# A change to a kernel

A Trainium2 kernel in raw Bass. Each change is traced through the code before it is run; then its result is given, and at the end why.

## The inputs

From the reference program:

~~~python
kernel_name = 'mk_lm_tower_d1_tok_ids2048_r4_551424'
~~~

The reference program's inputs, by name, type and shape:

~~~text
x: int32 [4, 512]
L0_tok_W: float32 [32000, 512]
L0_tok_delta_values: float32 [32768]
L0_tok_token_indices: int32 [64]
L0_attn_norm_w: float32 [512]
L0_attn_in_proj_w: float32 [6448, 512]
L0_attn_conv_w: float32 [3072, 4]
L0_attn_conv_b: float32 [3072]
L0_attn_dt_bias: float32 [48]
L0_attn_A_log: float32 [48]
L0_attn_D_param: float32 [48]
L0_attn_inner_norm_w: float32 [3072]
L0_attn_out_proj_w: float32 [512, 3072]
L0_attn_conv_state: float32 [1, 3072, 3]
L0_attn_ssm_state: float32 [1, 48, 128, 64]
L0_ffn_w1: float32 [2048, 512]
L0_ffn_g1: float32 [512]
L0_ffn_w2: float32 [2048, 512]
L0_ffn_g2: float32 [512]
L0_ffn_w3: float32 [512, 2048]
L0_ffn_g3: float32 [2048]
~~~

## The kernel

This version passes the check below. Parts that the changes do not touch are left out, as marked.

~~~python
from contextlib import ExitStack
import numpy as np
import concourse.bass as bass
from concourse import mybir
F32 = mybir.dt.float32
F32R = mybir.dt.float32r
BF16 = mybir.dt.bfloat16
I32 = mybir.dt.int32
I16 = mybir.dt.int16
ALU = mybir.AluOpType
ACT = mybir.ActivationFunctionType
AX = mybir.AxisListType
P = 128
VOCAB, DIM, TRAINED = 32000, 512, 64
BATCH, SEQ = 4, 512
TOKENS = BATCH * SEQ
TILES = TOKENS // P
KT = DIM // P
HEADS, HEAD, STATE, TAPS = 48, 64, 128, 4
INNER = HEADS * HEAD
GH = 4
GC = GH * HEAD
GROUPS = HEADS // GH
GT = GC // P
CHUNKS = SEQ // P
SLOTS = BATCH * CHUNKS
HIDDEN = 2048
HT = HIDDEN // P
EPS_NORM, EPS_RMS, EPS_BIT = 1e-5, 1e-5, 1e-8
MAGIC = 12582912.0
OFFSET = 17280.0
RSQRT_GUESS = 1597463007.0
WCOLS = 2048
def newton_rsqrt(eng, sem, count, y, v, t, steps=3):
    def link(ins):
        nonlocal count
        count += 1
        ins.then_inc(sem, 1)
        eng.wait_ge(sem, count)
# ... lines 40 to 46 left out
def embed(nc, d, k):
    with ExitStack() as ctx:
        def sb(name, shape, dt=F32):
            return ctx.enter_context(nc.sbuf_tensor(name, shape, dt))
        def sem(name):
            return ctx.enter_context(nc.semaphore(name))
# ... lines 53 to 75 left out
        p_delta = [ctx.enter_context(nc.psum_tensor(f"p_delta{i}", [P, DIM], F32)) for i in range(4)]
        p_xt = [ctx.enter_context(nc.psum_tensor(f"p_xt{i}", [P, KT, P], F32)) for i in range(4)]
# ... lines 78 to 88 left out
        QT = TILES // 4
# ... lines 90 to 99 left out
            def chunk(n):
                if n >= 2:
                    sp.wait_ge(w_summed, n - 1)
                sp.dma_start(w_raw[:, n % 2, :], d["w_ffn"][n]).then_inc(w_loaded[n % 2], 16)
# ... lines 104 to 112 left out
        @block.gpsimd
        def _(pool):
            pool.wait_ge(ids_ready, 1)
            for t in range(TILES):
                pool.indirect_dma_start(out=h0[:, t, :], out_offset=None, in_=d["W"],
                                        in_offset=bass.IndirectOffsetOnAxis(ap=row_id[:, t:t + 1], axis=0)
                                        ).then_inc(gathered[t // QT], 16)
            for t in range(TILES):
                pool.wait_ge(x1_ready, t + 1)
                if t >= 2:
                    pool.wait_ge(resid_stored[t % 2], 16 * (t // 2))
                pool.tensor_tensor(resid[:, t % 2, :], h0[:, t, :], x1[:, t % 4, :], ALU.add
                                   ).then_inc(resid_ready, 1)
        @block.scalar
# ... lines 127 to 129 left out
            def sizes(n):
                act.wait_ge(w_loaded[n % 2], 16 * (n // 2 + 1))
                act.activation(w_raw[:, n % 2, :], w_raw[:, n % 2, :], ACT.Abs,
                               accum_out=k["w_sum"][:, n:n + 1]).then_inc(w_summed, 1)
            def normalised(t):
                if t >= 4:
                    act.wait_ge(xs_ready, t - 3)
                    act.wait_ge(resid_ready, t - 3)
                act.activation(x1[:, t % 4, :], h0[:, t, :], ACT.Identity, scale=root[:, 0, t:t + 1],
                               bias=shift[:, t:t + 1]).then_inc(x1_ready, 1)
# ... lines 140 to 173 left out
            def link(ins):
                nonlocal n
                n += 1
                ins.then_inc(chain, 1)
                dve.wait_ge(chain, n)
            def wrapped(f, wrap, ints):
                link(dve.tensor_copy(f, ints))
                link(dve.tensor_scalar(wrap, f, 0.0, float(VOCAB), ALU.is_lt, ALU.mult))
                link(dve.tensor_tensor(f, f, wrap, ALU.add))
# ... lines 183 to 231 left out
def decays(nc, d, k):
    with ExitStack() as ctx:
        def sb(name, shape, dt=F32):
            return ctx.enter_context(nc.sbuf_tensor(name, shape, dt))
        def sem(name):
            return ctx.enter_context(nc.semaphore(name))
        TC = TILES * HEADS
# ... lines 239 to 253 left out
        p_proj = [ctx.enter_context(nc.psum_tensor(f"p_bcd{i}", [P, SEQ], F32)) for i in range(2)]
        p_cb = ctx.enter_context(nc.psum_tensor("p_cb", [P, 4, P], F32))
        p_bt = ctx.enter_context(nc.psum_tensor("p_bt", [P, 4, P], F32))
        p_mean = ctx.enter_context(nc.psum_tensor("p_mean", [P, 512], F32))
# ... lines 258 to 285 left out
        @block.gpsimd
        def _(pool):
            pool.memset(k["rows"][:, :].bitcast(F32), 0.0).then_inc(zeroed, 1)
            pool.memset(k["cols"][:, :].bitcast(F32), 0.0).then_inc(zeroed, 1)
            pool.memset(k["y_acc"][:, :], 0.0)
            pool.memset(k["one_col"][:, :], 1.0)
            pool.memset(k["acc"][:, :, :], 0.0)
        @block.tensor
        def _(pe):
            def project(n, b, j):
                if n >= 2:
                    pe.wait_ge(*bank_read[n - 2])
                i = 0
                for w, x in ((w_hi, k["x_hi"]), (w_hi, k["x_lo"]), (w_lo, k["x_hi"])):
                    for c in range(KT):
                        last = pe.matmul(p_proj[n % 2][:, :], w[:, c, j * P:(j + 1) * P],
                                         x[:, c, b * SEQ:(b + 1) * SEQ], start=(i == 0), stop=(i == 3 * KT - 1))
                        i += 1
                last.then_inc(proj_done, 1)
# ... lines 305 to 311 left out
            for b in range(BATCH):
# ... lines 313 to 318 left out
                pe.wait_ge(evicted_v, b + 1)
                for q in range(CHUNKS):
                    at = slice((b * CHUNKS + q) * P, (b * CHUNKS + q + 1) * P)
                    last = pe.matmul(p_cb[:, q, :], b_t[:, at], k["c_t"][:, at], start=True, stop=True)
                last.then_inc(cb_done, 1)
                for q in range(CHUNKS):
                    at = slice((b * CHUNKS + q) * P, (b * CHUNKS + q + 1) * P)
                    last = pe.transpose(p_bt[:, q, :], b_t[:, at], k["ident"][:, :])
                last.then_inc(bt_done, 1)
        @block.scalar
        def _(act):
# ... lines 330 to 345 left out
            for b in range(BATCH):
# ... lines 347 to 352 left out
                act.wait_ge(bt_done, b + 1)
                act.activation(k["b_tok"][:, b * CHUNKS:(b + 1) * CHUNKS, :], p_bt[:, :, :], ACT.Identity
                               ).then_inc(bt_copied, 1)
        @block.vector
        def _(dve):
# ... lines 358 to 382 left out
            def copy_c(b):
                dve.wait_ge(proj_done, BATCH + 2 * b + 2)
                dve.tensor_copy(k["c_t"][:, b * SEQ:(b + 1) * SEQ], p_proj[1][:, :]).then_inc(evicted_v, 1)
            def mask_cb(b):
                dve.wait_ge(cb_done, b + 1)
                dve.tensor_tensor(k["cb"][:, b * CHUNKS:(b + 1) * CHUNKS, :], p_cb[:, :, :],
                                  tri[:, :].unsqueeze(1).to_broadcast([P, CHUNKS, P]), ALU.mult
                                  ).then_inc(cb_masked, 1)
            dve.wait_ge(steps_v, 1)
# ... lines 392 to 399 left out
            dve.wait_ge(hi_ready, 1)
            dve.tensor_tensor(cum_lo[:, :], cum[:, :], cum_hi[:, :], ALU.subtract).then_inc(lo_ready, 1)
            for b in (2, 3):
                copy_c(b)
                mask_cb(b)
def count(per_group, g, local):
    return g * per_group + local
def mixer(nc, d, k):
    with ExitStack() as ctx:
        def sb(name, shape, dt=F32):
            return ctx.enter_context(nc.sbuf_tensor(name, shape, dt))
        def sem(name):
            return ctx.enter_context(nc.semaphore("mx_" + name))
        PIECE = WCOLS // 4
        stage = sb("stage", [P, 2, DIM])
        wi_hi = sb("wi_hi", [P, 2 * GT, KT, P], F32R)
        wi_lo = sb("wi_lo", [P, 2 * GT, KT, P], F32R)
        wo_hi = sb("wo_hi", [P, GT, DIM], F32R)
        wo_lo = sb("wo_lo", [P, GT, DIM], F32R)
        half = sb("half", [P, 12])
        params = sb("params", [P, 18])
        head_in = sb("head_in", [P, GT, TAPS - 1])
        inv_now = sb("inv_now", [P, 1])
        piece = sb("piece", [P, PIECE], BF16)
        conv = sb("conv", [P, 2, GT, SEQ])
        th_x = sb("th_x", [P, SEQ])
        z2 = sb("z2", [P, 2, GT, SEQ])
        x_tok = sb("x_tok", [P, 2, CHUNKS, GC])
        m_t = sb("m_t", [P, 2, GH, P])
        e_last = sb("e_last", [P, 2, GH])
        e_row = sb("e_row", [P, GH, P])
        c_dec = sb("c_dec", [P, GH, P])
        x_dec = sb("x_dec", [P, GH, HEAD])
        y = sb("y", [P, GT, P])
        h_first = sb("h_first", [P, GH, HEAD])
        h_next = sb("h_next", [P, GH, HEAD])
        h_dec = sb("h_dec", [P, GH, HEAD])
        sq = sb("sq", [P, GT, 2, P])
        gate = sb("gate", [P, GT, P])
        g_hi = sb("g_hi", [P, 2, GT, P], F32R)
        g_lo = sb("g_lo", [P, 2, GT, P], F32R)
        def bank(name, shape):
            return ctx.enter_context(nc.psum_tensor(name, shape, F32))
        p_proj = [bank(f"p_proj{i}", [P, SEQ]) for i in range(2)]
        p_d = bank("p_d", [P, GH, P])
        p_y = [bank(f"p_y{i}", [P, 512]) for i in range(2)]
        p_s = bank("p_s", [P, 512])
        p_xt = bank("p_xt", [P, CHUNKS, P])
        p_o = bank("p_o", [P, DIM])
        raw_in = [sem(f"raw_in{i}") for i in range(2)]
        par_in = sem("par_in")
        tanh_done, piece_done, piece_stored = sem("tanh"), sem("piece"), sem("pstored")
        rows_in, e_in = sem("rows_in"), sem("e_in")
        h_in = sem("h_in")
        w_hi_done, w_lo_done = sem("w_hi"), sem("w_lo")
        par_done = sem("par")
        tables_done = sem("tables")
        proj_done = sem("proj")
        tap_done = sem("tap")
        conv_done = sem("conv")
        xth_done, zth_done = sem("xth"), sem("zth")
        x_done, z_done = sem("x"), sem("z")
        xt_done, xtok_done = sem("xt"), sem("xtok")
        d_done, relu_done, e_done = sem("d"), sem("relu"), sem("e")
        m_done, cdec_done, elast_done = sem("m"), sem("cdec"), sem("elast")
        y_mm, y_done = sem("y_mm"), sem("y")
        xdec_done, s_done, hdec_done, h_done = sem("xdec"), sem("s"), sem("hdec"), sem("h")
        gate_done, ghi_done, glo_done = sem("gate"), sem("ghi"), sem("glo")
        sq_done, sqa_done, o_done, acc_done = sem("sq"), sem("sqa"), sem("o"), sem("acc")
        PAR = 7
        TAP_OPS = 4
        def wait(eng, s, per_group, g, local, unit=1):
            v = count(per_group, g, local)
            if isinstance(v, int) and v <= 0:
                return
            eng.wait_ge(s, v * unit)
        PIECE_SLOTS = (4, 7, 13, 15)
        def exists(g, slot):
            return not isinstance(g, int) or 0 <= g * SLOTS + slot < GROUPS * SLOTS
        def groups(eng, body):
            for s in range(-4, SLOTS):
                body(0, s)
            with eng.Fori(1, GROUPS - 1) as g:
                for s in range(SLOTS):
                    body(g, s)
            for s in range(SLOTS + 2):
                body(GROUPS - 1, s)
        def kind(s):
            return (s + 4) // 4, s % 4, s % 4 < GT
        def x_count(i, j):
            return GT * i + j + 1
        def state_count(i, q):
            return (CHUNKS - 1) * i + min(q + 1, CHUNKS - 1)
        block = ctx.enter_context(nc.Block())
        @block.sync
        def _(sp):
            def load_weights(g, n, src):
                if n < 2:
                    wait(sp, piece_done, 4, g, 0)
                    wait(sp, w_lo_done, 6, g, 4)
                elif n < 4:
                    wait(sp, piece_done, 4, g, n - 1)
                else:
                    wait(sp, w_lo_done, 6, g, 4 + n - 1)
                sp.dma_start(stage[:, n % 2, :], src).then_inc(raw_in[n % 2], 16)
            def load_piece(g, i):
                if i >= 2 and not exists(g, SLOTS):
                    wait(sp, piece_done, 4, g, i - 1)
                else:
                    wait(sp, w_lo_done, 6, g, 4 + i + 1 + (2 if i >= 2 else 0))
                sp.dma_start(stage[:, i % 2, 0:PIECE], d["w_ffn"][g, :, i * PIECE:(i + 1) * PIECE]
                             ).then_inc(raw_in[i % 2], 16)
            def store_piece(g, i):
                wait(sp, piece_done, 4, g, i + 1)
                sp.dma_start(d["tern"][g, :, i * PIECE // 2:(i + 1) * PIECE // 2], piece[:, :].bitcast(F32)).then_inc(piece_stored, 16)
            def load_params(g):
                wait(sp, par_done, PAR, g, 0)
                sp.dma_start(params[:, :], d["params"][g]).then_inc(par_in, 16)
            def load_rows(g, s):
                wait(sp, d_done, 16, g, s)
                at = slice((s % SLOTS) * P, (s % SLOTS + 1) * P)
                gg = g + s // SLOTS
                heads = bass.ds(gg * GH, GH)
                sp.dma_start(k["rows"][0:2, :].bitcast(F32).rearrange("r (h t) -> r h t", h=GH),
                             d["cum"][:, heads, at]).then_inc(rows_in, 16)
                for part in range(2):
                    sp.dma_start(k["cols"][2 + part * GH:2 + (part + 1) * GH, :].bitcast(F32),
                                 d["cum"][part, heads, at]).then_inc(rows_in, 16)
            def load_e(g, s):
                of = d["ecum"][g + s // SLOTS, s % SLOTS].partition_broadcast(P)
                wait(sp, cdec_done, 16, g, s)
                wait(sp, hdec_done, 12, g, state_count((s - 1) // CHUNKS, (s - 1) % CHUNKS))
                sp.dma_start(e_row[:, :, :].rearrange("p h c -> p (h c)"), of).then_inc(e_in, 16)
            def body(g, s):
                if s == -4:
                    load_params(0)
                    for n in range(2, 6):
                        if n >= 4:
                            wait(sp, w_lo_done, 6, 0, n - 3)
                        sp.dma_start(stage[:, n % 2, :], d["w_in"][0, n - 2]).then_inc(raw_in[n % 2], 16)
                    sp.dma_start(h_first[:, :, :], d["h_first"][0]).then_inc(h_in, 16)
                    load_rows(0, 0)
                    load_e(0, 0)
                if s == 5:
                    store_piece(g, 0)
                if s == 8:
                    store_piece(g, 1)
                if s == 14:
                    store_piece(g, 2)
                if s == 1 and not (isinstance(g, int) and g == 0):
                    store_piece(g - 1, 3)
                if s == SLOTS + 1:
                    store_piece(g, 3)
                if s == 0:
                    for n in range(2):
                        load_weights(g, n, d["w_out"][g, n])
                if -1 <= s and exists(g, s + 2):
                    load_rows(g, s + 2)
                if 0 <= s and exists(g, s + 1):
                    load_e(g, s + 1)
                if s in (2, 3):
                    load_piece(g, s - 2)
                if s == 12:
                    for i in (2, 3):
                        load_piece(g, i)
                if s in (6, 8, 9, 10) and exists(g, SLOTS):
                    j = (6, 8, 9, 10).index(s)
                    load_weights(g, j + 2, d["w_in"][g + 1, j])
                if s == 4 and exists(g, SLOTS):
                    load_params(g + 1)
                if s == 14 and exists(g, SLOTS):
                    wait(sp, y_mm, 16, g, 13)
                    wait(sp, hdec_done, 12, g, 10)
                    sp.dma_start(h_first[:, :, :], d["h_first"][g + 1]).then_inc(h_in, 16)
            groups(sp, body)
            sp.wait_ge(piece_stored, 16 * 4 * GROUPS)
        @block.tensor
        def _(pe):
            def split_products(out, *passes):
                for p, (w, x, before) in enumerate(passes):
                    if before is not None:
                        wait(pe, *before)
                    for c in range(len(w)):
                        last = pe.matmul(out, w[c], x[c], start=(p == 0 and c == 0),
                                         stop=(p == len(passes) - 1 and c == len(w) - 1))
                return last
            def body(g, s):
                if exists(g, s + 1):
                    wait(pe, relu_done, 16, g, s + 1)
                    wait(pe, rows_in, 48, g, 3 * (s + 2), 16)
                    pe.matmul(p_d[:, :, :], k["cols"][:, :], k["rows"][:, :].rearrange("r (h t) -> r h t", h=GH),
                              start=True, stop=True).then_inc(d_done, 1)
                if exists(g, s + 4):
                    i, j, is_x = kind(s)
                    b = i % BATCH
                    if i % BATCH == 0:
                        wait(pe, w_lo_done, 6, g, (6 if i else 0) + j + 1)
                    if is_x:
                        wait(pe, z_done, 8, g, x_count(i - 1, j))
                    else:
                        wait(pe, conv_done, 8 * TAP_OPS, g, TAP_OPS * x_count(i, j - GT))
                    at = slice(b * SEQ, (b + 1) * SEQ)
                    w_hi, w_lo = ([w[:, j, c, :] for c in range(KT)] for w in (wi_hi, wi_lo))
                    x_hi, x_lo = ([k[x][:, c, at] for c in range(KT)] for x in ("x_hi", "x_lo"))
                    split_products(p_proj[j % 2][:, :], (w_hi, x_hi, None), (w_hi, x_lo, None), (w_lo, x_hi, None)
                                   ).then_inc(proj_done, 1)
                if exists(g, s - 2):
                    wait(pe, acc_done, 16, g, s - 2)
                    y_hi, y_lo = ([y_part[:, s % 2, c, :] for c in range(GT)] for y_part in (g_hi, g_lo))
                    w_hi, w_lo = ([w[:, c, :] for c in range(GT)] for w in (wo_hi, wo_lo))
                    rounded, rest = (ghi_done, 16, g, s - 1), (glo_done, 16, g, s - 1)
                    if s == 2:
                        wait(pe, w_hi_done, 6, g, 6)
                        last = split_products(p_o[:, :], (y_hi, w_hi, rounded), (y_lo, w_hi, rest),
                                              (y_hi, w_lo, (w_lo_done, 6, g, 6)))
                    else:
                        last = split_products(p_o[:, :], (y_hi, w_hi, rounded), (y_hi, w_lo, None),
                                              (y_lo, w_hi, rest))
                    last.then_inc(o_done, 1)
                i, q = s // CHUNKS, s % CHUNKS
                if exists(g, s):
                    wait(pe, y_done, 16, g, s - 1)
                    if q == 0:
                        state = h_first
                        if i == 0:
                            wait(pe, h_in, 1, g, 1, 16)
                        wait(pe, xtok_done, 8, g, x_count(i, GT - 1))
                    else:
                        state = h_next
                        wait(pe, h_done, 12, g, state_count(i, q - 1))
                    wait(pe, cdec_done, 16, g, s + 1)
                    wait(pe, m_done, 16, g, s + 1)
                    for j in range(GT):
                        pair = [(h, p_y[s % 2][(h % 2) * HEAD:(h % 2 + 1) * HEAD, j * P:(j + 1) * P])
                                for h in (2 * j, 2 * j + 1)]
                        for h, to in pair:
                            pe.matmul(to, state[:, h, :], c_dec[:, h, :], start=True, stop=False)
                        for h, to in pair:
                            last = pe.matmul(to, x_tok[:, i % 2, q, h * HEAD:(h + 1) * HEAD], m_t[:, s % 2, h, :],
                                             start=False, stop=True)
                    last.then_inc(y_mm, 1)
                if q >= 2 and exists(g, s + 4):
                    j = q - 2
                    wait(pe, x_done, 8, g, x_count(i + 1, j))
                    wait(pe, xtok_done, 8, g, x_count(i + 1, j) - 1)
                    for c in range(CHUNKS):
                        last = pe.transpose(p_xt[:, c, :], conv[:, (i + 1) % 2, j, c * P:(c + 1) * P],
                                            k["ident"][:, :])
                    last.then_inc(xt_done, 1)
                if q < CHUNKS - 1 and exists(g, s):
                    wait(pe, xdec_done, 12, g, state_count(i, q))
                    wait(pe, h_done, 12, g, state_count(i, q) - 1)
                    pe.matmul(p_s[:, 0:GC], k["b_tok"][:, s % SLOTS, :],
                              x_dec[:, :, :].rearrange("p h c -> p (h c)"), start=True, stop=True
                              ).then_inc(s_done, 1)
            groups(pe, body)
        @block.scalar
        def _(act):
            def weight_hi(g, n):
                if isinstance(g, int) and g < 0:
                    act.wait_ge(raw_in[n % 2], 16 * (n // 2))
                else:
                    wait(act, raw_in[n % 2], 5, g, 2 + (n // 2 + 1 if n < 2 else n // 2 + 2), 16)
                if n < 2:
                    wait(act, o_done, 16, g, 0)
                    wait(act, par_done, PAR, g, PAR)
                    act.activation(wo_hi[:, n, :], stage[:, n % 2, :], ACT.Identity,
                                   scale=half[:, 6 * n + 5:6 * n + 6]).then_inc(w_hi_done, 1)
                else:
                    wait(act, proj_done, 16, g, 12 + n - 2 + 1)
                    act.activation(wi_hi[:, n - 2, :, :].rearrange("p c m -> p (c m)"), stage[:, n % 2, :],
                                   ACT.Identity).then_inc(w_hi_done, 1)
            def piece_tanh(g, i):
                k_th = (2, 2, 5, 5)[i] if exists(g, SLOTS) or i < 2 else 3
                wait(act, raw_in[i % 2], 5, g, 2 + k_th, 16)
                wait(act, tables_done, 1, g, 1)
                act.activation(stage[:, i % 2, 0:PIECE], stage[:, i % 2, 0:PIECE], ACT.Tanh, scale=inv_now[:, 0:1]
                               ).then_inc(tanh_done, 1)
            def body(g, s):
# ... lines 679 to 681 left out
                if exists(g, s + 1):
# ... lines 683 to 686 left out
                    act.activation(m_t[:, (s + 1) % 2, :, :], m_t[:, (s + 1) % 2, :, :], ACT.Exp, scale=-1.0
                                   ).then_inc(e_done, 1)
                i, q = s // CHUNKS, s % CHUNKS
                if q < CHUNKS - 1 and exists(g, s):
                    wait(act, xtok_done, 8, g, x_count(i, GT - 1))
                    wait(act, elast_done, 16, g, s + 1)
                    wait(act, s_done, 12, g, state_count(i, q) - 1)
                    for h in range(GH):
                        ins = act.activation(x_dec[:, h, :], x_tok[:, i % 2, q, h * HEAD:(h + 1) * HEAD], ACT.Identity,
# ... lines 696 to 704 left out
                if exists(g, s + 1):
                    wait(act, e_done, 16, g, s + 2)
                    wait(act, xdec_done, 12, g, state_count((s - 1) // CHUNKS, (s - 1) % CHUNKS))
                    act.activation(e_last[:, (s + 1) % 2, :].unsqueeze(2), m_t[:, (s + 1) % 2, :, P - 1:P], ACT.Identity
                                   ).then_inc(elast_done, 1)
# ... lines 710 to 712 left out
                if exists(g, s + 4):
                    wait(act, proj_done, 16, g, 4 * i + j + 1)
                    if is_x:
# ... lines 716 to 718 left out
                        act.activation(conv[:, i % 2, j, :], p_proj[j % 2][:, :], ACT.Identity,
                                       bias=half[:, 6 * j + 4:6 * j + 5], scale=half[:, 6 * j + 3:6 * j + 4]
                                       ).then_inc(tap_done, 1)
                    else:
                        wait(act, gate_done, 16, g, 4 * (i - 1))
                        act.activation(z2[:, i % 2, j - GT, :], p_proj[j % 2][:, :], ACT.Tanh, scale=0.5
# ... lines 725 to 730 left out
                if j in (1, 2) and exists(g, s + 3):
                    wait(act, conv_done, 8 * TAP_OPS, g, TAP_OPS * x_count(i, j - 1))
                    wait(act, x_done, 8, g, x_count(i, j - 1) - 1)
                    act.activation(th_x[:, :], conv[:, i % 2, j - 1, :], ACT.Tanh).then_inc(xth_done, 1)
                i, q = s // CHUNKS, s % CHUNKS
                if q >= 2 and exists(g, s + 4):
                    j = q - 2
# ... lines 738 to 744 left out
        def _(dve):
            def weight_lo(g, n):
                wait(dve, w_hi_done, 6, g, 4 + n + 1)
                if n < 2:
                    dve.scalar_tensor_tensor(out=wo_lo[:, n, :], in0=stage[:, n % 2, :],
                                             scalar=half[:, 6 * n + 5:6 * n + 6], in1=wo_hi[:, n, :],
                                             op0=ALU.mult, op1=ALU.subtract).then_inc(w_lo_done, 1)
                else:
                    dve.tensor_tensor(wi_lo[:, n - 2, :, :].rearrange("p c m -> p (c m)"), stage[:, n % 2, :],
                                      wi_hi[:, n - 2, :, :].rearrange("p c m -> p (c m)"), ALU.subtract
                                      ).then_inc(w_lo_done, 1)
# ... lines 756 to 767 left out
                                                 scalar=half[:, 6 * j + tap:6 * j + tap + 1], in1=head_in[:, j, at],
                                                 op0=ALU.mult, op1=ALU.add).then_inc(par_done, 1)
            def tables(g):
                dve.tensor_copy(inv_now[:, :], k["inv_all"][:, bass.ds(g, 1)]).then_inc(tables_done, 1)
            def round_piece(g, i):
                wait(dve, tanh_done, 4, g, i + 1)
                wait(dve, piece_stored, 4, g, i, 16)
                dve.tensor_scalar(piece[:, :], stage[:, i % 2, 0:PIECE], MAGIC, -MAGIC, ALU.add, ALU.add
                                  ).then_inc(piece_done, 1)
            def body(g, s):
                if s == -4:
                    parameters(0)
                    tables(0)
                    for n in range(2, 6):
                        weight_lo(-1, n)
                if exists(g, s - 1):
                    wait(dve, y_done, 16, g, s)
                    wait(dve, glo_done, 16, g, s - 1)
                    i, q = (s - 1) // CHUNKS, (s - 1) % CHUNKS
                    wait(dve, z_done, 8, g, x_count(i, GT - 1))
                    dve.tensor_tensor(gate[:, :, :], y[:, :, :],
                                      z2[:, i % 2, :, q * P:(q + 1) * P], ALU.mult).then_inc(gate_done, 1)
                if exists(g, s - 1):
                    wait(dve, ghi_done, 16, g, s)
                    wait(dve, o_done, 16, g, s - 3)
                    dve.tensor_tensor(g_lo[:, (s - 1) % 2, :, :], gate[:, :, :], g_hi[:, (s - 1) % 2, :, :],
                                      ALU.subtract).then_inc(glo_done, 1)
                if s == 2:
                    for n in range(2):
                        weight_lo(g, n)
                i, j, is_x = kind(s)
                if j in (2, 3) and exists(g, s + 2):
                    wait(dve, xth_done, 8, g, x_count(i, j - 2))
                    dve.scalar_tensor_tensor(out=conv[:, i % 2, j - 2, :], in0=th_x[:, :], scalar=1.0,
                                             in1=conv[:, i % 2, j - 2, :], op0=ALU.add, op1=ALU.mult
                                             ).then_inc(x_done, 1)
                i, j, is_x = kind(s - 1)
                if s > -4 and exists(g, s + 3):
                    if is_x:
                        n = x_count(i, j)
                        wait(dve, par_done, PAR, g, PAR * (i // BATCH) + PAR)
                        wait(dve, tap_done, 8, g, n)
                        cv = conv[:, i % 2, j, :]
                        for tap in (2, 1, 0):
                            back = TAPS - 1 - tap
                            wait(dve, conv_done, 8 * TAP_OPS, g, TAP_OPS * (n - 1) + back - 1)
                            dve.scalar_tensor_tensor(out=cv[:, back:], in0=p_proj[j % 2][:, 0:SEQ - back],
                                                     scalar=half[:, 6 * j + tap:6 * j + tap + 1], in1=cv[:, back:],
                                                     op0=ALU.mult, op1=ALU.add).then_inc(conv_done, 1)
                        wait(dve, conv_done, 8 * TAP_OPS, g, TAP_OPS * n - 1)
                        dve.tensor_tensor(cv[:, 0:TAPS - 1], cv[:, 0:TAPS - 1], head_in[:, j, :], ALU.add
                                          ).then_inc(conv_done, 1)
                    else:
                        n = x_count(i, j - GT)
                        wait(dve, zth_done, 8, g, n)
                        dve.scalar_tensor_tensor(out=z2[:, i % 2, j - GT, :], in0=z2[:, i % 2, j - GT, :], scalar=1.0,
                                                 in1=p_proj[j % 2][:, :], op0=ALU.add, op1=ALU.mult
                                                 ).then_inc(z_done, 1)
                if exists(g, s + 1):
                    wait(dve, e_done, 16, g, s + 2)
                    wait(dve, elast_done, 16, g, s + 2)
                    m_now = m_t[:, (s + 1) % 2, :, :]
                    dve.tensor_tensor(m_now, m_now,
                                      k["cb"][:, (s + 1) % SLOTS, :].unsqueeze(1).to_broadcast([P, GH, P]), ALU.mult
                                      ).then_inc(m_done, 1)
                if 8 <= s < 12 and exists(g, SLOTS):
                    weight_lo(g, s - 6)
                if s in PIECE_SLOTS:
                    round_piece(g, PIECE_SLOTS.index(s))
                i, q = s // CHUNKS, s % CHUNKS
                if exists(g, s - 2):
                    wait(dve, o_done, 16, g, s - 1)
                    t = (s - 2) % SLOTS
                    dve.tensor_tensor(k["acc"][:, t, :], k["acc"][:, t, :], p_o[:, :], ALU.add
                                      ).then_inc(acc_done, 1)
                if exists(g, s):
                    wait(dve, y_mm, 16, g, s + 1)
                    wait(dve, x_done, 8, g, x_count(i, GT - 1))
                    wait(dve, sq_done, 16, g, s)
                    wait(dve, gate_done, 16, g, s)
                    for j in range(GT):
                        ins = dve.scalar_tensor_tensor(out=y[:, j, :], in0=conv[:, i % 2, j, q * P:(q + 1) * P],
                                                       scalar=k["d_chan"][:, bass.ds(g * GT + j, 1)],
                                                       in1=p_y[s % 2][:, j * P:(j + 1) * P],
                                                       op0=ALU.mult, op1=ALU.add)
                    ins.then_inc(y_done, 1)
                if s >= -1 and exists(g, s + 1):
                    at = slice(((s + 1) % SLOTS) * P, ((s + 1) % SLOTS + 1) * P)
                    wait(dve, e_in, 16, g, s + 2, 16)
                    wait(dve, y_mm, 16, g, s + 1)
                    dve.tensor_tensor(c_dec[:, :, :], e_row[:, :, :],
                                      k["c_t"][:, at].unsqueeze(1).to_broadcast([P, GH, P]), ALU.mult
                                      ).then_inc(cdec_done, 1)
                if exists(g, s):
                    if q < CHUNKS - 1:
                        wait(dve, s_done, 12, g, state_count(i, q))
                        wait(dve, hdec_done, 12, g, state_count(i, q))
                        dve.tensor_tensor(h_next[:, :, :], h_dec[:, :, :],
                                          p_s[:, 0:GC].rearrange("p (h c) -> p h c", h=GH), ALU.add
                                          ).then_inc(h_done, 1)
                if s == 15 and exists(g, SLOTS):
                    tables(g + 1)
                if s == 10 and exists(g, SLOTS):
                    wait(dve, tap_done, 8, g, 8)
                    wait(dve, conv_done, 8 * TAP_OPS, g, 8 * TAP_OPS)
                    parameters(g + 1)
            groups(dve, body)
        @block.gpsimd
        def _(pool):
            def body(g, s):
                if exists(g, s - 1) and s % 2 == 0:
                    wait(pool, sq_done, 16, g, s)
                    at = slice(((s - 2) % SLOTS) * P, ((s - 2) % SLOTS + 2) * P)
                    for j in range(GT):
                        wait(pool, sqa_done, 16, g, s - 2 + j)
                        pool.tensor_tensor(k["y_acc"][:, at], k["y_acc"][:, at],
                                           sq[:, j, :, :].rearrange("p n t -> p (n t)"), ALU.add
                                           ).then_inc(sqa_done, 1)
                if s >= -1 and exists(g, s + 1):
                    i, q = (s + 1) // CHUNKS, (s + 1) % CHUNKS
                    at = slice(((s + 1) % SLOTS) * P, ((s + 1) % SLOTS + 1) * P)
                    wait(pool, e_in, 16, g, s + 2, 16)
                    if q < CHUNKS - 1:
                        if q == 0:
                            state = h_first
                            if i % BATCH == 0:
                                wait(pool, h_in, 1, g, i // BATCH + 1, 16)
                        else:
                            state = h_next
                        wait(pool, h_done, 12, g, state_count(i, q) - 1)
                        pool.tensor_tensor(h_dec[:, :, :], state[:, :, :],
                                           e_row[:, :, P - 1:P].to_broadcast([P, GH, HEAD]), ALU.mult
                                           ).then_inc(hdec_done, 1)
            groups(pool, body)
def ffn(nc, d, k):
    with ExitStack() as ctx:
        def sb(name, shape, dt=F32):
            return ctx.enter_context(nc.sbuf_tensor(name, shape, dt))
        def sem(name):
            return ctx.enter_context(nc.semaphore("ff_" + name))
        h1 = k["acc"]
        n_w = 3 * HIDDEN * DIM // P // WCOLS
        per_w = n_w // 3
        NQ = HIDDEN // DIM
        HH = HT // 2
        tern = sb("tern", [P, 3, KT * HIDDEN], BF16)
        AHEAD = 4
        resid = sb("ff_resid", [P, AHEAD, DIM])
        g12 = sb("g12", [P, 2, DIM])
        g3 = sb("g3", [P, HIDDEN])
        stats = sb("ff_stats", [P, TILES, 6])
        mv = sb("ff_mv", [P, TILES, 2])
        names = ("ff_r", "ff_tmp", "ff_v", "ff_rn", "ff_minus")
        r, tmp, v, rn, minus_mean = (sb(n, [P, TILES]) for n in names)
        ath = k["ath"]
        u12 = sb("u12", [P, 2, DIM])
        size12, top12, scale12 = (sb(n, [P, 2]) for n in ("size12", "top12", "scale12"))
        deq12 = sb("deq12", [P, 2, 2])
        q12 = sb("q12", [P, 2, DIM])
        q_t = sb("q_t", [P, 2, 2 * KT, P], BF16)
        sw = sb("sw", [P, 2, DIM])
        h = sb("ff_h", [P, 2, HIDDEN])
        u3 = sb("u3", [P, 2, HIDDEN])
        hsq = sb("hsq", [P, HIDDEN], BF16)
        hss = sb("hss", [P, 2])
        size3, ms3, rb3, t3, top3, scale3 = (sb(n, [P, 1]) for n in ("size3", "ms3", "rb3", "t3", "top3", "scale3"))
        deq3 = sb("deq3", [P, 2])
        q3 = sb("q3", [P, HIDDEN])
        q3_t = sb("q3_t", [P, HT, P], BF16)
        res = sb("res", [P, 2, DIM])
        def bank(name, shape, dt=F32):
            return ctx.enter_context(nc.psum_tensor(name, shape, dt))
        p1 = [bank(f"p_w1_{i}", [P, DIM]) for i in range(2)]
        p2 = [bank(f"p_w2_{i}", [P, DIM]) for i in range(2)]
        p_q = bank("p_q", [P, 2 * KT, P], BF16)
        p_h = [bank(f"p_h{i}", [P, HH, P], BF16) for i in range(2)]
        p_o = bank("p_out", [P, DIM])
        loaded, g3_loaded, first, y_summed = sem("loaded"), sem("g3_loaded"), sem("first"), sem("y_summed")
        resid_in = [sem(f"resid{i}") for i in range(AHEAD)]
        h1_done, up_in, down_in = sem("h1"), sem("up_in"), sem("down_in")
        prep_step, deq_done = sem("prep_step"), sem("deq")
        q12_done, qt_done, qtc_done = sem("q12"), sem("qt"), sem("qtc")
        w12_done, sw_done, h_done = sem("w12"), sem("sw"), sem("h")
        hss_done, u3_ready = sem("hss"), sem("u3r")
        hid_step, q3_done = sem("hid_step"), sem("q3")
        deq3_done = sem("deq3")
        ht_done, htc_done, o_done, res_done = sem("ht"), sem("htc"), sem("o"), sem("res")
        out_done = [sem(f"out{i}") for i in range(2)]
        PREP_STEPS, HIDDEN_STEPS = 6, 16
        def wait(eng, s, per_tile, t, local=0, unit=1):
            g, k_th = t
            value = (2 * per_tile * unit) * g + (per_tile * k_th + local) * unit
            if isinstance(value, int) and value <= 0:
                return
            eng.wait_ge(s, value)
        def tile(t, off):
            return t[0], t[1] + off
        def exists(t):
            return not isinstance(t[0], int) or 0 <= 2 * t[0] + t[1] < TILES
        def number(t):
            return 2 * t[0] + t[1]
        def low_half(a, at):
            return a.bitcast(BF16)[:, 2 * at:2 * (at + P):2]
        def slots(eng, body):
            for t in range(6):
                body((0, t))
            with eng.Fori(3, TILES // 2 - 1) as g:
                for t in range(2):
                    body((g, t))
            for t in range(TILES - 2, TILES + 3):
                body((0, t))
        block = ctx.enter_context(nc.Block())
        @block.sync
        def _(sp):
            def residual(n):
                if n >= AHEAD:
                    sp.wait_ge(h1_done, n - AHEAD + 1)
                sp.dma_start(resid[:, n % AHEAD, :], d["resid"][n]).then_inc(resid_in[n % AHEAD], 16)
            for n in range(TILES):
                residual(n)
                if n % 2:
                    i = n // 2
                    sp.dma_start(tern[:, i // per_w, (i % per_w) * WCOLS:(i % per_w + 1) * WCOLS].bitcast(F32), d["tern"][i]
                                 ).then_inc(up_in, 16)
                if n == 1:
                    for w in range(2):
                        sp.dma_start(g12[:, w, :], d["g12"][w].partition_broadcast(P)).then_inc(loaded, 16)
            sp.dma_start(g3[:, :], d["g3"].partition_broadcast(P)).then_inc(g3_loaded, 16)
            for i in range(per_w):
                sp.dma_start(tern[:, 2, i * WCOLS:(i + 1) * WCOLS].bitcast(F32), d["tern"][2 * per_w + i]).then_inc(down_in, 16)
            def body(t):
                u = tile(t, -3)
                if exists(u):
                    wait(sp, res_done, 1, u, 1)
                    sp.dma_start(d["out"][bass.ds(number(u) * P, P), :], res[:, u[1] % 2, :]
                                 ).then_inc(out_done[u[1] % 2], 16)
            slots(sp, body)
            for i in range(2):
                sp.wait_ge(out_done[i], 16 * TILES // 2)
        @block.tensor
        def _(pe):
            def turn_inputs(t):
                wait(pe, q12_done, 2, t, 2)
                wait(pe, qtc_done, 1, t)
                for w in range(2):
                    for c in range(KT):
                        last = pe.transpose(p_q[:, w * KT + c, :], low_half(q12[:, w, :], c * P), k["ident_b"][:, :])
                last.then_inc(qt_done, 1)
            def turn_hidden(t, half):
                wait(pe, q3_done, 1, t, 1)
                wait(pe, htc_done, 2, t, half - 1)
                for c in range(HH):
                    at = (half * HH + c) * P
                    last = pe.transpose(p_h[half][:, c, :], low_half(q3[:, :], at), k["ident_b"][:, :])
                last.then_inc(ht_done, 1)
            def up(t, n):
                wait(pe, qtc_done, 1, t, 1)
                wait(pe, h_done, NQ, t, n - 1)
                for w, p in ((0, p1), (1, p2)):
                    for c in range(KT):
                        at = c * HIDDEN + n * DIM
                        last = pe.matmul(p[n % 2][:, :], q_t[:, t[1] % 2, w * KT + c, :], tern[:, w, at:at + DIM],
                                         start=(c == 0), stop=(c == KT - 1))
                last.then_inc(w12_done, 1)
            def down(t):
                wait(pe, res_done, 1, t)
                for c in range(HT):
                    if c % HH == 0:
                        wait(pe, htc_done, 2, t, 1 + c // HH)
                    last = pe.matmul(p_o[:, :], q3_t[:, c, :], tern[:, 2, c * DIM:(c + 1) * DIM],
                                     start=(c == 0), stop=(c == HT - 1))
                last.then_inc(o_done, 1)
# ... lines 1040 to 1045 left out
            def body(t):
                back = tile(t, -2)
                if isinstance(t[0], int) and t[1] == 2:
                    pe.wait_ge(down_in, 16 * per_w)
                for n in range(NQ):
                    if exists(t):
                        up(t, n)
                    if n in (1, 2) and exists(back):
                        turn_hidden(back, n - 1)
                    if n == 3 and exists(tile(t, 1)):
                        turn_inputs(tile(t, 1))
                if exists(back):
                    down(back)
# ... lines 1059 to 1061 left out
            def scaled_inputs(t):
                wait(act, prep_step, PREP_STEPS, t, PREP_STEPS)
                wait(act, qt_done, 1, t)
                for w in range(2):
                    act.activation(q12[:, w, :], u12[:, w, :], ACT.Copy, scale=scale12[:, w:w + 1],
                                   bias=MAGIC + OFFSET).then_inc(q12_done, 1)
            def scaled_hidden(t):
                wait(act, hid_step, HIDDEN_STEPS, t, HIDDEN_STEPS)
                wait(act, ht_done, 2, t)
                act.activation(q3[:, :], u3[:, t[1] % 2, :], ACT.Copy, scale=scale3[:, 0:1], bias=MAGIC + OFFSET
                               ).then_inc(q3_done, 1)
            def copy_inputs(t):
                wait(act, qt_done, 1, t, 1)
                wait(act, w12_done, NQ, tile(t, -1))
                act.activation(q_t[:, t[1] % 2, :, :], p_q[:, :, :].bitcast(I16), ACT.Copy, bias=-OFFSET
                               ).then_inc(qtc_done, 1)
            def copy_hidden(t, half):
                wait(act, ht_done, 2, t, half + 1)
                wait(act, o_done, 1, t)
                act.activation(q3_t[:, half * HH:(half + 1) * HH, :], p_h[half][:, :, :].bitcast(I16), ACT.Copy,
                               bias=-OFFSET).then_inc(htc_done, 1)
# ... lines 1083 to 1085 left out
            def body(t):
                back = tile(t, -2)
                for n in range(NQ):
                    if exists(t):
                        wait(act, w12_done, NQ, t, n + 1)
                        wait(act, deq_done, 1, t, 1)
                        wait(act, h_done, NQ, t, n - 1)
                        act.activation(sw[:, n % 2, :], p1[n % 2][:, :], ACT.Silu,
                                       scale=deq12[:, t[1] % 2, 0:1]).then_inc(sw_done, 1)
                    if n in (1, 2) and exists(back):
                        copy_hidden(back, n - 1)
                    if n == 3 and exists(tile(t, 1)):
                        copy_inputs(tile(t, 1))
                u = tile(t, -1)
                if exists(t):
                    wait(act, h_done, NQ, t, NQ)
                    wait(act, hss_done, 1, t)
                    act.activation(hsq[:, :], h[:, t[1] % 2, :], ACT.Square,
                                   accum_out=hss[:, t[1] % 2:t[1] % 2 + 1]).then_inc(hss_done, 1)
                if exists(tile(t, 2)):
                    scaled_inputs(tile(t, 2))
                if exists(u):
                    scaled_hidden(u)
            slots(act, body)
        @block.gpsimd
        def _(pool):
            pool.wait_ge(g3_loaded, 16)
            def body(t):
                if not exists(t):
                    return
                for n in range(NQ):
                    at = slice(n * DIM, (n + 1) * DIM)
                    wait(pool, h_done, NQ, t, n + 1)
                    wait(pool, q3_done, 1, t, -1)
                    pool.tensor_tensor(u3[:, t[1] % 2, at], h[:, t[1] % 2, at], g3[:, at], ALU.mult
                                       ).then_inc(u3_ready, 1)
            slots(pool, body)
        @block.vector
        def _(dve):
            n_first = 0
            def link(ins):
                nonlocal n_first
                n_first += 1
                ins.then_inc(first, 1)
                dve.wait_ge(first, n_first)
# ... lines 1131 to 1154 left out
            def prepare(t, step):
                def after(n):
                    wait(dve, prep_step, PREP_STEPS, t, n)
                def col(a):
                    return a[:, bass.ds(number(t), 1)]
# ... lines 1160 to 1177 left out
                elif step == 5:
                    wait(dve, q12_done, 2, t)
                    dve.reciprocal(scale12[:, :], top12[:, :]).then_inc(prep_step, 1)
                else:
                    after(5)
                    dve.tensor_scalar(scale12[:, :], scale12[:, :], 127.0, col(rn), ALU.mult, ALU.mult
                                      ).then_inc(prep_step, 1)
            def h1_of(t):
                return h1[:, bass.ds(number(t), 1), :].rearrange("p a c -> p (a c)")
            def hidden(t, step):
# ... lines 1188 to 1214 left out
                elif step == 15:
                    ins = dve.tensor_scalar(scale3[:, :], scale3[:, :], 127.0, rb3[:, 0:1], ALU.mult, ALU.mult)
                else:
                    dve.tensor_scalar(deq3[:, t[1] % 2:t[1] % 2 + 1], top3[:, :], ath[:, 2:3], None, ALU.mult
                                      ).then_inc(deq3_done, 1)
                    return
                ins.then_inc(hid_step, 1)
            def product(t, n):
                at = slice(n * DIM, (n + 1) * DIM)
                wait(dve, sw_done, NQ, t, n + 1)
                wait(dve, hss_done, 1, t, -1)
                wait(dve, u3_ready, NQ, t, -NQ)
                dve.scalar_tensor_tensor(out=h[:, t[1] % 2, at], in0=p2[n % 2][:, :],
                                         scalar=deq12[:, t[1] % 2, 1:2], in1=sw[:, n % 2, :],
                                         op0=ALU.mult, op1=ALU.mult).then_inc(h_done, 1)
            def result(t):
                wait(dve, o_done, 1, t, 1)
                wait(dve, deq3_done, 1, t, 1)
                g, k_th = t
                if not isinstance(g, int) or k_th >= 2:
                    dve.wait_ge(out_done[k_th % 2], 16 * g + 16 * (k_th // 2))
                dve.scalar_tensor_tensor(out=res[:, t[1] % 2, :], in0=p_o[:, :], scalar=deq3[:, t[1] % 2:t[1] % 2 + 1],
                                         in1=h1_of(t), op0=ALU.mult, op1=ALU.add).then_inc(res_done, 1)
# ... lines 1238 to 1240 left out
            def body(t):
                u, ahead = tile(t, -1), tile(t, 2)
                def hidden_steps(*steps):
                    if exists(u):
                        for step in steps:
                            hidden(u, step)
                def prepare_steps(*steps):
                    if exists(ahead):
                        for step in steps:
                            prepare(ahead, step)
                hidden_steps(0)
                for n in range(NQ):
                    hidden_steps(3 * n + 1)
                    if exists(t):
                        product(t, n)
                    hidden_steps(3 * n + 2)
                    if n:
                        prepare_steps(n - 1)
                    if n == 1 and exists(tile(t, -3)):
                        result(tile(t, -3))
                    hidden_steps(3 * n + 3)
                prepare_steps(3)
                hidden_steps(13)
                prepare_steps(4)
                hidden_steps(14)
                prepare_steps(5)
                hidden_steps(15)
                prepare_steps(6)
                hidden_steps(16)
            slots(dve, body)
def build(nc, d):
    d = dict(d)
    d["resid"] = nc.dram_tensor("resid_scratch", [TILES, P, DIM], F32, kind="Internal").ap()
    d["tern"] = nc.dram_tensor("tern_scratch", [GROUPS, P, WCOLS // 2], F32, kind="Internal").ap()
    d["cum"] = nc.dram_tensor("cum_scratch", [2, HEADS, TOKENS], F32, kind="Internal").ap()
    d["ecum"] = nc.dram_tensor("ecum_scratch", [GROUPS, TILES, GH * P], F32, kind="Internal").ap()
    with ExitStack() as ctx:
        def sb(name, shape, dt=F32):
            return ctx.enter_context(nc.sbuf_tensor(name, shape, dt))
# ... lines 1280 to 1289 left out
        with ExitStack() as inner:
            def sbi(name, shape, dt=F32):
                return inner.enter_context(nc.sbuf_tensor(name, shape, dt))
# ... lines 1293 to 1302 left out
            with ExitStack() as early:
                for name, dt in (("bcd_raw", F32), ("bcd_hi", F32R), ("bcd_lo", F32R)):
                    k[name] = early.enter_context(nc.sbuf_tensor(name, [P, KT, 3 * P], dt))
# ... lines 1306 to 1358 left out
def kernel(**inputs):
# ... lines 1360 to 1363 left out
    for name, a in layouts(**inputs).items():
        a = np.ascontiguousarray(a)
        arrays[f"in_{name}"] = a
        d[name] = nc.dram_tensor(f"in_{name}", a.shape, mybir.dt.from_np(a.dtype), kind="ExternalInput").ap()
    d["out"] = nc.dram_tensor("out_dram", [TOKENS, DIM], F32, kind="ExternalOutput").ap()
# ... lines 1369 to 1372 left out
~~~

## The check

Each version is built for the chip and then run in the instruction-level simulator with its race detector on. The run must end, and the outputs must be finite and agree with the reference within bounds. A version can fail by a data race, a semaphore race, a deadlock, NaN or inf, wrong values, a read of memory that it has not written, or a refusal by the build. The simulator fills memory that was never written with NaN and refuses most reads of bytes that still belong to an earlier tile.

## Change 1, to the kernel above

~~~diff
--- before.py
+++ after.py
@@ -527,8 +527,10 @@
                                  d["cum"][part, heads, at]).then_inc(rows_in, 16)
             def load_e(g, s):
                 of = d["ecum"][g + s // SLOTS, s % SLOTS].partition_broadcast(P)
-                wait(sp, cdec_done, 16, g, s)
-                wait(sp, hdec_done, 12, g, state_count((s - 1) // CHUNKS, (s - 1) % CHUNKS))
+                if (s - 1) % CHUNKS < CHUNKS - 1:
+                    wait(sp, hdec_done, 12, g, state_count((s - 1) // CHUNKS, (s - 1) % CHUNKS))
+                else:
+                    wait(sp, cdec_done, 16, g, s)
                 sp.dma_start(e_row[:, :, :].rearrange("p h c -> p (h c)"), of).then_inc(e_in, 16)
             def body(g, s):
                 if s == -4:
~~~

### Trace

1. The diff has one hunk, in `load_e` on the SP queue. The two unconditional waits before the DMA into `e_row` (`cdec_done` at 16g+s and `hdec_done` at `state_count` of slot s-1) become alternatives. If (s-1)%4 < 3, only `hdec_done` is waited; otherwise only `cdec_done`. The buffer is `e_row` [P, GH, P], a single copy. No shape, index, bank or increment changes.

2. Users of `e_row`. The DMA for slot s writes it. DVE reads it in `dve.tensor_tensor(c_dec[...], e_row[...], ...)` for every slot, with `cdec_done` +1. Pool reads it in `pool.tensor_tensor(h_dec[...], state, e_row[:, :, P - 1:P]...)` for slots with q<3, with `hdec_done` +1. The DMA for slot s therefore has to follow DVE's read of slot s-1 and, where q(s-1)<3, Pool's read too.

3. Branch s-1 with q=3 (s = 0, 4, 8, 12, 16). At s=4 the wait is `cdec_done` >= 4, which is DVE's read of slot 3. Pool does not read slot 3, and its read of slot 2 was waited for by `load_e(g,3)` earlier on SP (`hdec_done` 3). At s=0, g=0 the value is 0 and the wait is skipped, with nothing to protect. At s=16 it is 16g+16, slot 15's read. This branch holds.

4. Branch q(s-1)=1 or 2: does Pool's increment imply DVE's read? Take s=3, slot 2. `hdec_done` >= 3 comes from Pool's slot 2, which waits `h_done` >= state_count(0,2)-1 = 2. That increment is DVE's `h_next` in body(1), issued after c_dec for slot 2 in the same body(1). The Trainium skill gives VectorE a strict FIFO queue. So the order closes on DVE's queue for q=1 and 2.

5. Branch q(s-1)=0: s = 1, 5, 9, 13. Take s=5, slot 4. Pool waits `e_in` for 5 loads and `h_done` >= state_count(1,0)-1 = 3. The third `h_done` is from DVE body(2), since body(3) has q=3 and no `h_next`. DVE's c_dec for slot 4 is issued in body(3), after that increment. So `hdec_done` = 4 says nothing about c_dec of slot 4.
   For s=1, Pool's slot 0 waits only `h_in` 16, `e_in` 16 and `h_done` 0 (skipped). DVE's c_dec for slot 0 sits late in body(-1), behind `e_done` 1 and `elast_done` 1.

6. Does another SP wait cover it? Before `load_e(0,1)`, SP passes `load_weights` (w_lo_done 4, from DVE body(-4)) and `load_rows(0,2)`, waiting `d_done` 2. That is the p_d matmul for slot 1, first in PE body(0), behind `relu_done` 1, `rows_in` 96 and PE body(-1). PE body(-1) waits `conv_done` 8, `x_done` 2 and `xtok_done` 1; DVE's `x_done` 2 is issued early in body(-1), ahead of c_dec. PE's own `cdec_done` 1 wait comes after the p_d matmul. No path reaches c_dec of slot 0.

7. Part of ACT's body is left out, including the relu lines. Could relu of slot 0 wait for c_dec of slot 0? DVE issues that c_dec after the `m_now` product, which waits `e_done` 1, the Exp of slot 0 on the m_t that relu writes. Such a wait would close a cycle in the passing code, so the unseen lines cannot supply the order. For s=5 the picture is equal: `load_rows(g,6)` waits `d_done` 6, needing relu of slot 4, again before c_dec of slot 4. PE body(3)'s transposes need `x_done`, early in DVE body(3). At s=9, `store_piece(g,1)` waits `piece_done` 2, issued in DVE body(7) before c_dec of slot 8.

8. Other effects. Each wait value remains reachable, so no hang arises. `e_in` still has one SP queue as producer; Pool's read of slot s-1 is waited, but DVE may now be behind. DVE waits `e_in` >= 16(s) for slot s-1, and the next DMA for slot s could add to that same semaphore after its own 16 were complete, so the wait is already met. The open problem is the bytes of `e_row`.

9. Weighing: the write of `e_row` by `load_e(0,1)` and DVE's read of slot 0 are unordered, and the same recurs at s=5, 9, 13 in each group. If the DMA wins, c_dec takes the next slot's decay, giving wrong values, but the detector should meet the unordered pair first. The forecast is a data race on `e_row`.

Verdict before the run: it fails with a data race (chance of passing: 4 in 100).

### Result

The version failed with a data race.

~~~text
RaceCondition: Single-core race (core 0)
WRITE(e_row) without proper synchronization with prior op READ(e_row) which is DVE instruction #163, but this WRITE is only synchronized with DVE instructions through #160. The current op is SDMA packets on HWDGE queue of SP (qSPDynamicHW) engines 0,1,2,3,4,5,6,7,8,9,10,11,12,13,14,15 (#75 on engine 0).
Prior Instruction I-5593 : DVE TensorTensor wait:S[mx_e_in]>=16 out=[dt.float32@c_dec_set:[[512, 128], [1, 512]]] in=[dt.float32@e_row_set:[[512, 128], [1, 512]], dt.float32@c_t_set:[[2048, 128], [0, 4], [1, 128]]] op=AluOpType.mult  update:S[mx_cdec]++1
Current Instruction I-1087 :  SP DMACopy wait:S[mx_hdec]>=1 out=[dt.float32@e_row_set:[[512, 128], [1, 512]]] in=[dt.float32@ecum_scratch_set+512:[[0, 128], [1, 512]]] queue=qSPDynamicHW mode=Copy oob_is_err=True cce_op=AluOpType.bypass single_packet=False ant_dge_precooked=True  update:S[mx_e_in]+=16
~~~

## Trying a fix

Step 5 found this at s=1: I-1087 waits `mx_hdec`>=1 and is synchronized with DVE only through #160, while I-5593 (#163, `mx_e_in`>=16) still reads `e_row`. Slots after q=0, at s=1, 5, 9, 13, need `cdec_done` beside `hdec_done`; the other branches hold.

~~~diff
--- before.py
+++ after.py
@@ -530,5 +530,5 @@
                 if (s - 1) % CHUNKS < CHUNKS - 1:
                     wait(sp, hdec_done, 12, g, state_count((s - 1) // CHUNKS, (s - 1) % CHUNKS))
-                else:
+                if (s - 1) % CHUNKS in (0, CHUNKS - 1):
                     wait(sp, cdec_done, 16, g, s)
                 sp.dma_start(e_row[:, :, :].rearrange("p h c -> p (h c)"), of).then_inc(e_in, 16)
~~~

At s=1, 5, 9, 13 both readers are now waited for. After q=1 or 2, Pool's wait on `h_done` carries the earlier `c_dec` product through DVE's order; after q=3 only DVE reads. The values are those of the passing kernel, so no new deadlock is expected. The remaining risk is that the detector refuses the path from DVE through Pool to SP. Chance of passing: 94 in 100.

The patched version passed the check.

The pass confirms that `cdec_done` at q(s-1) = 0, beside `hdec_done`, supplies the missing order. It does not show s = 5, 9 and 13 failing on their own, and the patched version was not run on a chip. The patch cures the fault: `load_e` again waits for both readers after q = 0. It gives up the change's single wait at those slots and keeps it after q = 1, 2 and 3.

## Why change 1 failed

The rule comes from the code and the message: an overwrite must be ordered after every reader. Before the change, the unconditional `wait(sp, cdec_done, 16, g, s)` protected the read by DVE.

A chip can be harmed too: the Trainium skill's architecture overview says engines synchronise only through semaphores, so the next slot's row could reach `c_dec` (not run).

The trace in hindsight. Step 5 decided it, and its values hold on a recount: `state_count(1,0)` is 4, so Pool waits for `h_done` 3. Step 6's values hold as well (`d_done` 2, `rows_in` 96, `conv_done` 8, `x_done` 2, `xtok_done` 1).

Step 7 rested on the left-out relu lines, by a cycle argument through the printed Exp; the result settles slot 0 in its favour. The message did not name the recurrences at s = 5, 9 and 13, and they are likely. The trace never worked s = 1 for later groups; there `h_done` 12g comes from slot 14, with the `c_dec` in `body(15)`, so the gap is likely there as well. The patched version waits for `cdec_done` at all of these slots.

To carry over. When two waits guarding a single buffer with two readers are replaced by one of them, check for every slot phase, first of all the one after a slot that a chained count skips, that the remaining semaphore, or another wait on the path, implies the other reader's finished read.
